# A change to a kernel

A Trainium2 kernel in raw Bass. Each change is traced through the code before it is run; then its result is given, and at the end why.

## The inputs

From the reference program:

~~~python
kernel_name = 'mk_prb_d2_jaxref_r8_d1cbe7'
~~~

The reference program's inputs, by name, type and shape:

~~~text
L0_attn_tokens: float32 [8, 512, 128]
L0_attn_wq: float32 [8, 128, 64]
L0_attn_wk: float32 [8, 128, 64]
L0_attn_wv: float32 [8, 128, 64]
L0_attn_wo: float32 [8, 64, 128]
L0_attn_w_lr: float32 [128, 2]
L0_attn_w_target: float32 [128, 128]
L0_attn_w_gates: float32 [128, 8]
L0_attn_rms_w: float32 [128]
L0_ffn_gate_w: float32 [16, 128]
L0_ffn_gate_bias: float32 [16]
L0_ffn_w1: float32 [16, 64, 128]
L0_ffn_w2: float32 [16, 128, 64]
L0_ffn_w3: float32 [16, 64, 128]
L0_ffn_ws1: float32 [64, 128]
L0_ffn_ws2: float32 [128, 64]
L0_ffn_ws3: float32 [64, 128]
L1_attn_Wq: float32 [128, 128]
L1_attn_Wk: float32 [128, 128]
L1_attn_Wv: float32 [128, 128]
L1_attn_Wo: float32 [128, 128]
L1_ffn_Wqkv: float32 [6, 128, 3072]
L1_ffn_q_scale: float32 [6, 64]
L1_ffn_k_scale: float32 [6, 64]
L1_ffn_Wo: float32 [6, 1024, 128]
L1_ffn_ln_g: float32 [6, 128]
L1_ffn_ln_b: float32 [6, 128]
L1_ffn_W1: float32 [6, 128, 682]
L1_ffn_b1: float32 [6, 682]
L1_ffn_W2: float32 [6, 341, 128]
L1_ffn_b2: float32 [6, 128]
~~~

## The kernel

This version passes the check below. Parts that the changes do not touch are left out, as marked.

~~~python
from contextlib import ExitStack
import numpy as np
import concourse.bass as bass
from concourse import mybir
F32 = mybir.dt.float32
BF16 = mybir.dt.bfloat16
ALU = mybir.AluOpType
ACT = mybir.ActivationFunctionType
AX = mybir.AxisListType
P = 128
D = 128
B, N = 8, 512
T = N // P
NEG = -1.0e30
BANKS, BANK = 8, 512
# ... lines 16 to 20 left out
HG = 4
DEPTH, HL, EL, WIN = 6, 16, 64, 32
INNER = HL * EL
PAIRSL = INNER // P
DI = int(D * 4 * 2 / 3)
CW = [114, 114, 113]
QK_SCALE = 8.0
# ... lines 28 to 33 left out
        self.at = {k: n + 1 for n, k in enumerate(self.keys)}
# ... lines 35 to 37 left out
    def prime(self, eng, but=0):
# ... lines 39 to 45 left out
    def wait(self, eng, it, key):
        if key not in self.past:
            eng.wait_ge(self.sem, self.value(it, key))
    def wait_before(self, eng, it, key):
        if key not in self.past:
            eng.wait_ge(self.sem, self.before(it, key))
    def done(self, ins, key):
        assert self.keys[self.sent % self.n] == key, (key, self.keys[self.sent % self.n])
        self.sent += 1
        ins.then_inc(self.sem, 1)
def settle(eng, passed):
    eng.sem_inc(passed, 1)
class Ring:
    def __init__(self, filled, slots, banks=BANKS):
        self.steps = Steps(filled, [key for key, _ in slots])
        self.banks = banks
        self.index = {key: n for n, (key, _) in enumerate(slots)}
        self.readers = [r for _, r in slots]
    def bank(self, key):
        return self.index[key] % self.banks
    def take(self, pe, it, key):
        n = self.index[key]
        if n >= self.banks:
            for steps, k in self.readers[n - self.banks]:
                steps.wait(pe, it, k)
        else:
            last = max(m for m in range(len(self.readers)) if m % self.banks == n % self.banks)
            for steps, k in self.readers[last]:
                steps.wait_before(pe, it, k)
        return self.bank(key)
# ... lines 76 to 92 left out
SUMS = 8
def by_vector(n):
    return n % T == 2
def causal_order(heads):
    units = units_of(heads)
    for n in range(len(units) + PV_LAG):
        if n < len(units):
            yield "score", n
        if n - TURN_LAG in range(len(units)):
# ... lines 102 to 108 stand in the diff
        yield
    yield from work
def project(t):
    return [("qk", t, j) for j in range(4)] + [("v", t, j) for j in range(2)]
# ... lines 113 to 123 stand in the diff
    at = [((n + 0.5) / len(x), key) for x in (a, b) for n, key in enumerate(x)]
    return [key for _, key in sorted(at, key=lambda p: p[0])]
# ... lines 126 to 132 stand in the diff
class Shared:
    def __init__(self, nc, ctx):
        def sb(name, shape, dt=F32):
            return ctx.enter_context(nc.sbuf_tensor(name, shape, dt))
# ... lines 137 to 143 stand in the diff
        self.state = sb("state", [P, B + 1, N + 1])
        self.psum = [ctx.enter_context(nc.psum_tensor(f"psum{b}", [P, BANK], F32)) for b in range(BANKS)]
def pass0(nc, io, sh, ctx):
    ident, identb, maskc, state, psum = sh.ident, sh.identb, sh.maskc, sh.state, sh.psum
    eps5, epst = sh.eps5, sh.epst
    def sb(name, shape, dt=F32):
        return ctx.enter_context(nc.sbuf_tensor(name, shape, dt))
    def sem(name):
        return ctx.enter_context(nc.semaphore(name))
# ... lines 153 to 159 stand in the diff
    rmsw, gbias = sb("rmsw", [P, 1]), sb("gbias", [P, EXPERTS])
    w1, w3 = sb("w1", [P, (EXPERTS + 1) * INTER]), sb("w3", [P, (EXPERTS + 1) * INTER])
    w2 = sb("w2", [P, CH0 + 1, D])
# ... lines 163 to 167 left out
    x, xn, tn = (sb(n, [P, T, D]) for n in ("x", "xn", "tn"))
    square = sb("square", [P, T, D])
    stats, mv = sb("stats", [P, T, 6]), sb("mv", [P, T, 2])
# ... lines 171 to 195 left out
    const_loaded, const_made, x_loaded, stored = sem("const_loaded"), sem("const_made"), sem("x_loaded"), sem("stored")
    measured = steps("measured", ["var1", "var", "ms"])
    normed = steps("normed", ["x1n", "xn", "tn"])
    maxed = steps("maxed", units)
    turned_v = steps("turned_v", [u for u in units if u[1] % 2 == 0])
    inverted = steps("inverted", units)
# ... lines 202 to 204 left out
    rooted = steps("rooted", ["rstd1", "rstd", "rrms"])
# ... lines 206 to 209 left out
    exped = steps("exped", units)
    turned_s = steps("turned_s", [u for u in units if u[1] % 2 == 1])
    silued = steps("silued", range(CH0 + 1))
    scaled = steps("scaled0", [u for u in units if not by_vector(u[1])])
    outs = steps("outs", [("a", p) for p in range(PAIRS0)] + [("b", 0)])
    link, rlink, passed = sem("link"), sem("rlink"), sem("passed")
# ... lines 216 to 234 left out
    ring = Ring(sem("filled"), slots, BANKS - 2)
# ... lines 236 to 245 left out
    with nc.Block() as block:
        @block.sync
        def _(sp):
# ... lines 249 to 253 left out
            sp.dma_start(tie16[:, :, :], io["tie16"].partition_broadcast(P)).then_inc(const_loaded, 16)
            sp.dma_start(tie4[:, :, :], io["tie4"].partition_broadcast(P)).then_inc(const_loaded, 16)
            sp.dma_start(w2[:, 0:CH0, :], io["w2"]).then_inc(const_loaded, 16)
            sp.dma_start(w2[0:INTER, CH0, :], io["ws2"]).then_inc(const_loaded, 16)
            def load_x(one):
                sp.dma_start(x[:, :, :], io["x"][one].rearrange("s (t p) d -> p (s t) d", p=P)).then_inc(x_loaded, 16)
            load_x(slice(0, 1))
            sp.sem_inc(stored, 16)
# ... lines 262 to 269 left out
            sp.wait_ge(stored, 16 * B + 16)
        @block.gpsimd
        def _(pool):
            for dst, value in ((eps5[:, :], 1e-5), (epst[:, :], float(np.finfo(np.float32).eps)),
                               (sh.lnt[:, :], LN_TINY_HALF), (qz[:, :, :], 0.0),
                               (v1z[:, :, :, :], 0.0), (state[:, :, :], 0.0)):
                nc.gpsimd.memset(dst, value).then_inc(const_made, 1)
# ... lines 277 to 283 stand in the diff
                    if by_vector(n):
                        continue
                    p = prob[:, n % PROBS, 0:(i + 1) * P]
                    inverted.wait(pool, it, (tag, n))
# ... lines 288 to 299 left out
        def _(pe):
# ... lines 301 to 303 left out
            pe.wait_ge(const_made, ALL_MADE)
            def take(it, key):
                return psum[ring.take(pe, it, key)]
# ... lines 307 to 314 left out
            def causal(it, tag, heads, q_of, k_of, v_of):
# ... lines 316 to 430 left out
            def copy(it, key, dst, src=None, scale=1.0):
                ps = full(it, key)
                copied.done(nc.scalar.activation(dst, ps[:, :] if src is None else src(ps), ACT.Copy, scale=scale),
                            key if key not in names else names[key])
# ... lines 435 to 511 left out
        def _(dve):
# ... lines 513 to 628 left out
            with dve.Fori(0, B) as it:
# ... lines 630 to 653 left out
                moved.done(V.tensor_tensor(sumout[:, :, :], ps[:, :].rearrange("p (t d) -> p t d", t=T), x1[:, :, :],
                                           ALU.add), "sum")
                chain.end()
def pass1(nc, io, sh, ctx):
# ... lines 658 to 664 stand in the diff
            return ctx.enter_context(nc.sbuf_tensor(name, shape, dt))
        self.wqkv, self.wol = sb("wqkv", [P, 3 * INNER]), sb("wol", [P, PAIRSL, D])
# ... lines 667 to 669 left out
        self.qks = sb("qks", [P, 2, EL])
        self.rot = sb("rot", [P, 4, T, EL])
        self.rots = sb("rots", [P, 4, T, EL])
        self.xw = sb("xw", [P, N + 1])
        self.xm = sb("xm", [P, N + 1])
# ... lines 675 to 690 stand in the diff
        self.x2, self.x2T = sb("x2", [P, T, D]), sb("x2T", [P, N])
# ... lines 692 to 706 stand in the diff
        found = lambda keys: [x for x in map(step_of, keys) if x is not None]
        keys = found(order)
        return Steps(sem(name), keys, set(found(BODY)) - set(keys))
    def place(*kinds, only=lambda where: True):
        return lambda key: key[1:] if key[0] in kinds and only(key[1:]) else None
# ... lines 712 to 715 left out
    scaled = sem("scaled")
    summed_rot = steps("summed_rot", place("qk"))
    rotated = Steps(sem("rotated"), [] if last_part else pieces, pieces if last_part else ())
    weighed = steps("weighed", place("s"))
    parts = steps("parts", place("qk"))
# ... lines 721 to 728 stand in the diff
    left = steps("left", last_of("y2", "state"))
    squared = steps("squared", place("qk"))
    vcopied = steps("vcopied", place("v"))
# ... lines 732 to 739 stand in the diff
    def readers(key):
        kind, at = key[0], key[1:]
        if kind == "qk":
            return [(squared, at)]
        if kind == "v":
            return [(vcopied, at)]
# ... lines 746 to 756 stand in the diff
            return [(mid, "xm")]
# ... lines 758 to 766 left out
    ring = Ring(sem("filledl"), [(key, readers(key)) for key in order])
    def wait_made(steps, eng, it, key, before):
# ... lines 769 to 776 stand in the diff
            def load_output(layer):
                sp.dma_start(wol[:, :, :], io["wol"][layer].rearrange("l (c p) d -> p (l c) d", p=P)).then_inc(o_loaded, 16)
            def load_ffn(layer):
                sp.dma_start(w1l[:, :], io["w1l"][layer].rearrange("l p n -> p (l n)")).then_inc(ffn_loaded, 16)
                for dst, name in ((lng, "lng"), (lnb, "lnb"), (b2l, "b2l")):
                    sp.dma_start(dst[:, :], io[name][layer].rearrange("l p -> p l")).then_inc(ffn_loaded, 16)
                at = 0
                for c, m in enumerate(CW):
                    sp.dma_start(w2l[0:m, c, :], io["w2l"][layer][:, at:at + m, :].rearrange("l p d -> p (l d)")
                                 ).then_inc(ffn_loaded, 16)
                    for a in range(2):
# ... lines 788 to 814 stand in the diff
            for s in (summed_rot, rotated, weighed):
                s.prime(pool)
            pool.sem_inc(scaled, 4)
            def work(it, s, key):
                kind, at = key[0], key[1:]
# ... lines 820 to 827 stand in the diff
                    for j in range(4):
                        ring.steps.wait(pool, it, ("t", (t - 1) % T, j))
# ... lines 830 to 836 stand in the diff
                        ring.steps.wait(pool, it, key)
# ... lines 838 to 856 stand in the diff
            with pool.Fori(0, DEPTH) as l:
# ... lines 858 to 869 stand in the diff
                        work(it, s, key)
# ... lines 871 to 880 stand in the diff
                    last = nc.tensor.matmul(ps[:, :], xw[:, t * P:(t + 1) * P], wqkv[:, col:col + BANK],
                                            start=True, stop=True)
                elif kind == "t":
                    wait_made(rotated, pe, it, at, t == T - 1)
# ... lines 885 to 925 stand in the diff
                    for c in range(PAIRSL):
                        last = nc.tensor.matmul(ps[:, :], wol[:, c, :], oTl[:, c, :],
                                                start=(c == 0), stop=(c == PAIRSL - 1))
                elif kind == "xt":
                    pe.wait_ge(ffn_loaded, rest_loads(l, s) * (16 * FFN_LOADS))
                    mid.wait(pe, it, "xm")
                    for c in range(T):
                        last = nc.tensor.transpose(ps[:, c * P:(c + 1) * P], xm[:, c * P:(c + 1) * P], ident[:, :])
                elif kind == "xn":
                    ffn.wait(pe, it, "x2")
                    for c in range(T):
                        last = nc.tensor.transpose(ps[:, c * P:(c + 1) * P], x2[:, c, :], ident[:, :])
                elif kind in ("gate", "up"):
                    if key == ("gate", 0):
                        ffn.wait(pe, it, "x2T")
                    col = (DI if kind == "gate" else 0) + sum(CW[:t])
                    last = nc.tensor.matmul(ps[0:CW[t], :], w1l[:, col:col + CW[t]], x2T[:, :], start=True, stop=True)
                else:
                    hidden.wait(pe, it, 2)
# ... lines 945 to 951 left out
            with pe.Fori(0, DEPTH) as l:
                with pe.Fori(0, B) as s:
                    it = l * B + s
                    pe.wait_ge(qkv_loaded, l * 48 + 48)
                    fetched.wait_before(pe, it, "xw")
                    for key in order:
# ... lines 958 to 972 stand in the diff
                    parts.wait(act, it, at)
                    n = 4 * t + at[1]
                    if n >= 2:
                        summed.wait(act, it, pieces[n - 2])
                    else:
# ... lines 978 to 984 stand in the diff
                        rooted.done(nc.scalar.activation(rn[:, t % 2, :], lns[:, :], ACT.Exp, scale=-0.5,
                                                         bias=sh.lnt[:, 0:1]), t)
# ... lines 987 to 1009 stand in the diff
                elif kind == "xt":
                    ffn.wait(act, it, "var")
                    chain.link(it, nc.scalar.activation(lnv[:, :], mv[:, :, 1], ACT.Ln, bias=sh.eps5[:, 0:1]))
                    rooted.done(nc.scalar.activation(rstd[:, :], lnv[:, :], ACT.Exp, scale=-0.5), "ffn")
                elif kind == "gate":
                    if t == 0:
                        act.wait_ge(ffn_loaded, rest_loads(l, s) * (16 * FFN_LOADS))
                    if t == 2:
                        hidden.wait(act, it, 0)
# ... lines 1019 to 1027 left out
            with act.Fori(0, DEPTH) as l:
                with act.Fori(0, B) as s:
                    it = l * B + s
                    for key in order:
                        read(it, l, s, key)
# ... lines 1033 to 1041 stand in the diff
            def unshift(ins_of, it_rows=((0, HALF, 0), (HALF, D, 1))):
                for a, b, d in it_rows:
                    last = ins_of(a, b, d)
                return last
            def sum_squares(it, piece):
                squared.wait(dve, it, piece)
# ... lines 1048 to 1057 stand in the diff
                if kind == "v" and at[1] == 0:
# ... lines 1059 to 1065 stand in the diff
                    j = at[1]
                    if t >= 2:
                        rotated.wait(dve, it, (t - 2, j))
# ... lines 1069 to 1095 stand in the diff
                        ALU.add)), "xm")
                elif kind == "xt":
# ... lines 1098 to 1104 left out
                    ffn.wait(dve, it, "var")
                    rooted.wait(dve, it, "ffn")
# ... lines 1107 to 1110 left out
                elif kind == "xn":
                    dve.wait_ge(ffn_loaded, rest_loads(l, s) * (16 * FFN_LOADS))
                    ffn.done(V.tensor_scalar(x2T[:, :], ps[:, :], lng[:, 0:1], lnb[:, 0:1], ALU.mult, ALU.add), "x2T")
                elif kind == "up":
                    m = CW[t]
                    gelued.wait(dve, it, t)
# ... lines 1117 to 1135 left out
def pass2(nc, io, sh, ctx):
    ident, state, psum = sh.ident, sh.state, sh.psum
    def sb(name, shape, dt=F32):
        return ctx.enter_context(nc.sbuf_tensor(name, shape, dt))
# ... lines 1140 to 1142 left out
    straight, turned, added, loaded, stored, passed = (sem(n) for n in ("straight", "turned", "added", "loaded",
                                                                         "stored2", "passed2"))
    tokens = "s (t p) d -> p (s t) d"
    with nc.Block() as block:
# ... lines 1147 to 1166 left out
        def _(pe):
# ... lines 1168 to 1175 left out
        def _(dve):
            dve.sem_inc(added, 1)
            with dve.Fori(0, B) as s:
# ... lines 1179 to 1181 left out
                nc.vector.tensor_tensor(out[:, :, :], psum[0][:, :].rearrange("p (t d) -> p t d", t=T), sums[:, :, :],
                                        ALU.add).then_inc(added, 1)
LINKS0 = 26
LINKS1 = 1
def build(nc, io):
    with ExitStack() as ctx:
        sh = Shared(nc, ctx)
# ... lines 1189 to 1194 left out
def rotary():
    f = np.float32
    half = np.arange(0, EL, 2, dtype=f)
# ... lines 1198 to 1202 left out
    power = (tok - N // 2) / (WIN // 2)
    scale = base[None, :] ** power[:, None].astype(np.float64)
# ... lines 1205 to 1218 stand in the diff
    a = {k: np.asarray(v) for k, v in inputs.items()}
    f = np.float32
    causal, window = masks()
    pick = np.zeros((EXPERTS, CH0, P), f)
    for e in range(EXPERTS):
        pick[e, e // 2, (e % 2) * INTER:(e % 2 + 1) * INTER] = 1.0
# ... lines 1225 to 1230 stand in the diff
        "x": a["L0_attn_tokens"],
        "wq0": flat(a["L0_attn_wq"]), "wk0": flat(a["L0_attn_wk"]), "wv0": flat(a["L0_attn_wv"]),
        "wo0": a["L0_attn_wo"].reshape(PAIRS0, P, D).transpose(1, 0, 2),
        "wgates": a["L0_attn_w_gates"], "wroute": a["L0_ffn_gate_w"].T,
        "rmsw": a["L0_attn_rms_w"].reshape(D, 1), "gbias": a["L0_ffn_gate_bias"],
        "w1": up(a["L0_ffn_w1"], a["L0_ffn_ws1"]), "w3": up(a["L0_ffn_w3"], a["L0_ffn_ws3"]),
# ... lines 1237 to 1243 stand in the diff
    arrays = {f"in_{k}": np.ascontiguousarray(v) for k, v in arrays.items()}
    nc = bacc.Bacc("TRN2", target_bir_lowering=False, num_devices=1)
    io = {k[3:]: nc.dram_tensor(k, v.shape, mybir.dt.from_np(v.dtype), kind="ExternalInput").ap()
          for k, v in arrays.items()}
    io["out"] = nc.dram_tensor("out", (B, N, D), F32, kind="ExternalOutput").ap()
    io["sums"] = nc.dram_tensor("sums", (B, N, D), F32, kind="Internal").ap()
# ... lines 1250 to 1252 left out
~~~

## The check

Each version is built for the chip and then run in the instruction-level simulator with its race detector on. The run must end, and the outputs must be finite and agree with the reference within bounds. A version can fail by a data race, a semaphore race, a deadlock, NaN or inf, wrong values, a read of memory that it has not written, or a refusal by the build. The simulator fills memory that was never written with NaN and refuses most reads of bytes that still belong to an earlier tile. The race detector takes semaphore waits and drains, with what follows from them, as order. Queue order serves between TensorE's matmuls and transposes, except in the row-tile case below; on another engine it does not order a compute instruction's write after an earlier compute instruction's read, whatever the distance. It also counts as data races, when nothing orders them, two engines on one PSUM bank and 32-partition quadrant, reads included; two matmuls from different row tiles of one tiling mode into one bank and quadrant; and two Pool instructions in which different Q7 cores both read or both write the same 16 partitions, the cores being counted from each operand's start partition. A wait on an engine's compute instruction covers its earlier compute instructions. Most reads of SBUF or PSUM bytes last written under another tensor's name are refused, padding included.

## Change 1, to the kernel above

~~~diff
--- before.py
+++ after.py
@@ -102,7 +102,9 @@
             yield "turn", n - TURN_LAG
         if n >= PV_LAG:
             yield "pv", n - PV_LAG
-SCORE_HEADS = [(0, 3), (3, 6), (6, 9), (9, 12), (12, 14), (14, 16)]
+PARITIES = 2
+WK = 2 * WIN
+MOVES = [6, 8, 8, 8]
 NEXT_AT = 8
 def later(n, work):
     for _ in range(n):
@@ -113,11 +115,11 @@
 def turn(t):
     return [("t", t, j) for j in range(4)]
 def score(t):
-    return [("s", t, g) for g in range(len(SCORE_HEADS))]
+    return [("s", t, p) for p in range(PARITIES)]
 def turn_probs(t):
-    return [("pt", t, k) for k in range(4)] + ([("pp", t)] if t else [])
+    return [("pt", t, k) for k in range(2)]
 def output(t):
-    return [("o", t, n) for n in range(2)]
+    return [("o", t, p) for p in range(PARITIES)]
 def hidden_chunks():
     return [(a, c) for c in range(3) for a in ("gate", "up")]
 def mix(a, b):
@@ -126,7 +128,7 @@
 BODY = (mix(project(0), turn(3) + turn_probs(2)) + score(3) + output(2)
         + mix(project(1), turn(0) + turn_probs(3)) + score(0) + output(3)
         + mix(project(2), turn(1) + [("y",)] + turn_probs(0)) + [("xt",)] + score(1) + output(0) + [("xn",)]
-        + mix(project(3), turn(2) + turn_probs(1)) + score(2)[:3] + hidden_chunks() + score(2)[3:] + output(1) + [("y2",)])
+        + mix(project(3), turn(2) + turn_probs(1)) + score(2) + hidden_chunks() + output(1) + [("y2",)])
 OF_LAST = (turn(3) + turn_probs(2) + score(3) + output(2) + turn_probs(3) + output(3)
            + [("y",), ("xt",), ("xn",)] + hidden_chunks() + [("y2",)])
 TRIPS = DEPTH * B
@@ -137,7 +139,7 @@
         self.ident = sb("ident", [P, P])
         self.identb = sb("identb", [P, P], BF16)
         self.maskc = sb("maskc", [P, P], BF16)
-        self.maskw = sb("maskw", [P, WIN + P], BF16)
+        self.maskw = sb("maskw", [P, 2, WK], BF16)
         self.eps5 = sb("eps5", [P, 1])
         self.epst = sb("epst", [P, 1])
         self.lnt = sb("lnt", [P, 1])
@@ -153,7 +155,7 @@
     def steps(name, keys):
         return Steps(sem(name), keys)
     GR = H0 + EXPERTS
-    maskc_f, maskw_f = sb("maskc_f", [P, P]), sb("maskw_f", [P, WIN + P])
+    maskc_f, maskw_f = sb("maskc_f", [P, P]), sb("maskw_f", [P, 2, WK])
     wq, wk, wv = (sb(n, [P, H0 * E0]) for n in ("wq", "wk", "wv"))
     wo = sb("wo", [P, PAIRS0, D])
     wgr = sb("wgr", [P, GR])
@@ -277,7 +279,7 @@
             pool.wait_ge(const_loaded, ALL_LOADED)
             nc.gpsimd.tensor_copy(identb[:, :], ident[:, :]).then_inc(const_made, 1)
             nc.gpsimd.tensor_copy(maskc[:, :], maskc_f[:, :]).then_inc(const_made, 1)
-            nc.gpsimd.tensor_copy(sh.maskw[:, :], maskw_f[:, :]).then_inc(const_made, 1)
+            nc.gpsimd.tensor_copy(sh.maskw[:, :, :], maskw_f[:, :, :]).then_inc(const_made, 1)
             scaled.prime(pool)
             def causal(it, tag, heads):
                 for n, (h, i) in enumerate(units_of(heads)):
@@ -658,7 +660,6 @@
     buf = Buffers(nc, ctx)
     transformer(nc, io, sh, buf, ctx, BODY)
     transformer(nc, io, sh, buf, ctx, OF_LAST)
-WK = WIN + P
 class Buffers:
     def __init__(self, nc, ctx):
         def sb(name, shape, dt=F32):
@@ -675,16 +676,16 @@
         self.sq = sb("sq", [P, 2, BANK])
         self.ss, self.ssc = sb("ss", [P, 2 * HL]), sb("ssc", [P, 2, 2 * HL])
         self.lns, self.rn = sb("lns", [P, 2 * HL]), sb("rn", [P, 2, 2 * HL])
-        self.cosd, self.sind = sb("cosd", [P, 2, 4, BANK]), sb("sind", [P, 2, 4, BANK])
+        self.cs = sb("cs", [P, 2, 4, 2, BANK])
         self.qk = sb("qk", [P, 4, BANK])
-        self.qzl = sb("qzl", [P, 2, HL, P])
-        self.kTl = sb("kTl", [P, PAIRSL, N])
-        self.vl = sb("vl", [P, T, INNER])
-        self.negmaxl = sb("negmaxl", [P, 2, HL])
-        self.probl = sb("probl", [P, 2, HL, WK])
-        self.pT = sb("pT", [P, HL, P])
-        self.pP = sb("pP", [P, HL, WIN])
-        self.suml, self.rs = sb("suml", [P, 2, HL]), sb("rs", [P, 2, HL])
+        self.qTl = sb("qTl", [P, 2, PAIRSL, P])
+        self.kTl = sb("kTl", [P, PAIRSL, WIN + N])
+        self.vl = sb("vl", [P, T, PARITIES, BANK])
+        self.vw = sb("vw", [P, 2, 3, BANK])
+        self.negmaxl = sb("negmaxl", [P, 2, PAIRSL, PARITIES])
+        self.probl = sb("probl", [P, 2, PAIRSL, PARITIES, WK])
+        self.pT = sb("pT", [P, PAIRSL, P])
+        self.suml, self.rs = sb("suml", [P, 2, PAIRSL, PARITIES]), sb("rs", [P, 2, PAIRSL, PARITIES])
         self.oTl = sb("oTl", [P, PAIRSL, N])
         self.stats, self.mv = sb("statsl", [P, T, 6]), sb("mvl", [P, T, 2])
         self.lnv, self.rstd = sb("lnvl", [P, T]), sb("rstdl", [P, T])
@@ -692,15 +693,16 @@
         self.gel, self.hf = sb("gel", [P, 2, N]), sb("hf", [P, 3, N])
         self.qkv_loaded, self.o_loaded, self.ffn_loaded, self.rot_loaded, self.made = (
             ctx.enter_context(nc.semaphore(n)) for n in ("qkv_loaded", "o_loaded", "ffn_loaded", "rot_loaded", "made"))
+        self.vmoved = [ctx.enter_context(nc.semaphore(f"vmoved{t}")) for t in range(T)]
 def transformer(nc, io, sh, buf, ctx, order):
     last_part = order is OF_LAST
     ident, identb, maskw, state, psum = sh.ident, sh.identb, sh.maskw, sh.state, sh.psum
     wqkv, wol, w1l, w2l, b1l, lng, lnb, b2l = buf.wqkv, buf.wol, buf.w1l, buf.w2l, buf.b1l, buf.lng, buf.lnb, buf.b2l
     qks, rot, rots, xw, xm, sq, ss, ssc = buf.qks, buf.rot, buf.rots, buf.xw, buf.xm, buf.sq, buf.ss, buf.ssc
-    lns, rn, cosd, sind, qk, qzl, kTl, vl = buf.lns, buf.rn, buf.cosd, buf.sind, buf.qk, buf.qzl, buf.kTl, buf.vl
-    negmaxl, probl, pT, pP, suml, rs, oTl, stats = buf.negmaxl, buf.probl, buf.pT, buf.pP, buf.suml, buf.rs, buf.oTl, buf.stats
+    lns, rn, cs, qk, qTl, kTl, vl, vw = buf.lns, buf.rn, buf.cs, buf.qk, buf.qTl, buf.kTl, buf.vl, buf.vw
+    negmaxl, probl, pT, suml, rs, oTl, stats = buf.negmaxl, buf.probl, buf.pT, buf.suml, buf.rs, buf.oTl, buf.stats
     mv, lnv, rstd, x2, x2T, gel, hf, qkv_loaded = buf.mv, buf.lnv, buf.rstd, buf.x2, buf.x2T, buf.gel, buf.hf, buf.qkv_loaded
-    o_loaded, ffn_loaded, rot_loaded, made = buf.o_loaded, buf.ffn_loaded, buf.rot_loaded, buf.made
+    o_loaded, ffn_loaded, rot_loaded, made, vmoved = buf.o_loaded, buf.ffn_loaded, buf.rot_loaded, buf.made, buf.vmoved
     def sem(name):
         return ctx.enter_context(nc.semaphore(name + ("_tail" if last_part else "")))
     def steps(name, step_of):
@@ -721,8 +723,9 @@
     summed = steps("summed", place("qk"))
     clamped = steps("clamped", lambda key: key[1] if key[0] == "v" and key[2] == 0 else None)
     maxed = steps("maxedl", place("s"))
-    turned_v = steps("turned_vl", place("pt", only=lambda where: where[1] % 2 == 0))
-    inverted = steps("invertedl", place("s"))
+    centered = steps("centered", place("s"))
+    totalled = steps("totalled", place("s"))
+    inverted = steps("invertedl", lambda key: key[1] if key[0] == "s" and key[2] == 1 else None)
     mid = steps("mid", last_of("y", "xm"))
     ffn = Steps(sem("ffn"), ["var", "x2", "x2T"])
     hidden = steps("hidden", lambda key: key[1] if key[0] == "up" else None)
@@ -732,8 +735,7 @@
     rooted = steps("rootedl", lambda key: "ffn" if key[0] == "xt" else key[1] if key[0] == "v" and key[2] == 1 else None)
     tcopied = steps("tcopied", place("t"))
     exped = steps("expedl", place("s"))
-    turned_s = steps("turned_sl", lambda key: (key[1], "pp") if key[0] == "pp" else
-                     key[1:] if key[0] == "pt" and key[2] % 2 else None)
+    turned = steps("turnedl", place("pt"))
     ocopied = steps("ocopied", place("o"))
     gelued = steps("gelued", lambda key: key[1] if key[0] == "gate" else None)
     link, rlink, passed = sem("linkl"), sem("rlinkl"), sem("passedl")
@@ -746,11 +748,9 @@
         if kind == "t":
             return [(tcopied, at)]
         if kind == "s":
-            return [(exped, at)]
+            return [(centered, at)]
         if kind == "pt":
-            return [(turned_s if at[1] % 2 else turned_v, at)]
-        if kind == "pp":
-            return [(turned_s, (at[0], "pp"))]
+            return [(turned, at)]
         if kind == "o":
             return [(ocopied, at)]
         if kind == "y":
@@ -769,8 +769,10 @@
         (steps.wait_before if before else steps.wait)(eng, it, key)
     rest_at = lambda l, s: bass.ds((s + B - 1) % B + 1 - (l * B + s + TRIPS - 1) // TRIPS, 1)
     rest_loads = lambda l, s: (l * B + s + B - 1) // B + 1
-    def keys0(t):
-        return (t * P - WIN, 0) if t else (0, WIN)
+    def values(t, w, p):
+        if (w, p) in ((1, 0), (3, 1)):
+            return vl[64 * p:64 * p + 64, t, p, :]
+        return vw[64 * p:64 * p + 64, t % 2, {0: 0, 2: 1}.get(w, 2), :]
     with nc.Block() as block:
         @block.sync
         def _(sp):
@@ -788,27 +790,56 @@
                         sp.dma_start(b1l[0:m, a, c:c + 1], io["b1l"][layer][:, a * DI + at:a * DI + at + m]
                                      .rearrange("l p -> p l")).then_inc(ffn_loaded, 16)
                     at += m
+            def load_qkv(layer):
+                sp.dma_start(wqkv[:, :], io["wqkv"][layer].rearrange("l p n -> p (l n)")).then_inc(qkv_loaded, 16)
+            def move_values(it, t):
+                vcopied.wait(sp, it, (t, 1))
+                ring.steps.wait(sp, it, ("o", (t + 2) % T, 1))
+                settle(sp, passed)
+                for p in range(PARITIES):
+                    r = 64 * p
+                    if t:
+                        sp.dma_start(vw[r:r + WIN, t % 2, 0, :], vl[P - WIN:P, t - 1, p, :]).then_inc(vmoved[t], 16)
+                    sp.dma_start(vw[r + WIN:r + WK, t % 2, 0, :], vl[0:WIN, t, p, :]).then_inc(vmoved[t], 16)
+                    sp.dma_start(vw[r:r + WK, t % 2, 1, :], vl[WIN:WIN + WK, t, p, :]).then_inc(vmoved[t], 16)
+                    other = 64 - r
+                    sp.dma_start(vw[r:r + WK, t % 2, 2, :], vl[other:other + WK, t, p, :]).then_inc(vmoved[t], 16)
             if last_part:
                 return
+            for t in range(T):
+                sp.sem_inc(vmoved[t], 16 * MOVES[t])
             sp.dma_start(rot[:, :, :, :], io["rot"]).then_inc(rot_loaded, 16)
             load_output(slice(0, 1))
             load_ffn(slice(0, 1))
+            load_qkv(slice(0, 1))
+            sp.wait_ge(made, 9)
             with sp.Fori(0, DEPTH) as l:
                 it = l * B
                 one = bass.ds(l, 1)
-                ring.steps.wait_before(sp, it, ("v", T - 1, 1))
-                settle(sp, passed)
-                sp.dma_start(wqkv[:, :], io["wqkv"][one].rearrange("l p n -> p (l n)")).then_inc(qkv_loaded, 16)
                 sp.wait_ge(scaled, l * 4 + 4)
                 settle(sp, passed)
                 sp.dma_start(qks[:, 0, :], io["qs"][one].to_broadcast([P, EL])).then_inc(qkv_loaded, 16)
                 sp.dma_start(qks[:, 1, :], io["ks"][one].to_broadcast([P, EL])).then_inc(qkv_loaded, 16)
+                move_values(it, 0)
+                move_values(it, 1)
                 ring.steps.wait(sp, it, ("y",))
                 settle(sp, passed)
                 load_output(one)
+                move_values(it, 2)
+                move_values(it, 3)
                 left.wait(sp, it, "state")
                 settle(sp, passed)
                 load_ffn(one)
+                with sp.Fori(1, B - 1) as s:
+                    for t in range(T):
+                        move_values(it + s, t)
+                for t in range(T - 1):
+                    move_values(it + B - 1, t)
+                ring.steps.wait(sp, it + B - 1, ("v", T - 1, 1))
+                settle(sp, passed)
+                load_qkv(bass.ds((l + 1) % DEPTH, 1))
+                move_values(it + B - 1, T - 1)
+            sp.wait_ge(qkv_loaded, DEPTH * 48 + 16)
         FFN_LOADS = 4 + 3 * 3
         @block.gpsimd
         def _(pool):
@@ -820,8 +851,10 @@
                 if kind == "qk":
                     t, j = at
                     parts.wait(pool, it, at)
-                    summed_rot.done(nc.gpsimd.tensor_tensor(cosd[:, t % 2, j, :], cosd[:, t % 2, j, :],
-                                                            sind[:, t % 2, j, :], ALU.add), at)
+                    halves = lambda a: a.rearrange("p (h two c) -> p h two c", two=2, c=EL // 2)
+                    own = halves(cs[:, t % 2, j, 0, :])
+                    summed_rot.done(nc.gpsimd.tensor_tensor(own, own, halves(cs[:, t % 2, j, 1, :])[:, :, ::-1, :],
+                                                            ALU.add), at)
                 elif kind == "v" and at[1] == 1:
                     t = at[0]
                     rooted.wait(pool, it, t)
@@ -830,7 +863,7 @@
                         summed_rot.wait(pool, it, (t, j))
                         rotated.done(nc.gpsimd.tensor_tensor(
                             qk[:, j, :].rearrange("p (h c) -> p h c", c=EL),
-                            cosd[:, t % 2, j, :].rearrange("p (h c) -> p h c", c=EL),
+                            cs[:, t % 2, j, 0, :].rearrange("p (h c) -> p h c", c=EL),
                             rn[:, t % 2, 8 * j:8 * j + 8].unsqueeze(2).to_broadcast([P, 8, EL]), ALU.mult), (t, j))
                     if t == T - 1:
                         left.wait_before(pool, it, "state")
@@ -838,19 +871,19 @@
                         settle(pool, passed)
                         fetched.done(nc.gpsimd.tensor_copy(
                             xw[:, :], state[:, bass.ds((s + 1) % B, 1), :].rearrange("p s n -> p (s n)")), "xw")
-                elif kind == "s":
-                    t, g = at
-                    a, b = SCORE_HEADS[g]
-                    _, c0 = keys0(t)
-                    inverted.wait(pool, it, at)
-                    p = probl[:, t % 2, a:b, c0:WK]
-                    weighed.done(nc.gpsimd.tensor_tensor(
-                        p, p, rs[:, t % 2, a:b].unsqueeze(2).to_broadcast([P, b - a, WK - c0]), ALU.mult), at)
+                elif kind == "s" and at[1] == 1:
+                    t = at[0]
+                    inverted.wait(pool, it, t)
+                    for k in range(2):
+                        p = probl[:, t % 2, 4 * k:4 * k + 4, :, :].rearrange("p c two k -> p (c two) k")
+                        r = rs[:, t % 2, 4 * k:4 * k + 4, :].rearrange("p c two -> p (c two)")
+                        weighed.done(nc.gpsimd.tensor_tensor(p, p, r.unsqueeze(2).to_broadcast([P, 8, WK]), ALU.mult), (t, k))
             if last_part:
                 for key in order:
                     work(0, 0, key)
                 return
-            for dst in (qzl[:, :, :, :], xm[:, :], qk[:, :, :], kTl[:, :, :], probl[:, :, :, :], vl[:, :, :], oTl[:, :, :]):
+            for dst in (qTl[:, :, :, :], xm[:, :], qk[:, :, :], kTl[:, :, :], probl[:, :, :, :, :], vl[:, :, :, :],
+                        vw[:, :, :, :], pT[:, :, :], oTl[:, :, :]):
                 nc.gpsimd.memset(dst, 0.0).then_inc(made, 1)
             nc.gpsimd.tensor_copy(xw[:, :], state[:, 0, :]).then_inc(fetched.sem, 1)
             pool.wait_ge(rot_loaded, 16)
@@ -858,12 +891,11 @@
                 pool.wait_ge(qkv_loaded, l * 48 + 48)
                 parts.wait_before(pool, l * B, pieces[-1])
                 for a in range(2):
-                    scale = qks[:, a, :].rearrange("p (two c) -> p two c", two=2)
-                    for b, own in ((2 * a, scale), (2 * a + 1, scale[:, ::-1, :])):
+                    scale = qks[:, a, :]
+                    for b in (2 * a, 2 * a + 1):
                         nc.gpsimd.tensor_tensor(
-                            rots[:, b, :, :].rearrange("p t (two c) -> p t two c", two=2),
-                            rot[:, b, :, :].rearrange("p t (two c) -> p t two c", two=2),
-                            own.unsqueeze(1).to_broadcast([P, T, 2, EL // 2]), ALU.mult).then_inc(scaled, 1)
+                            rots[:, b, :, :], rot[:, b, :, :],
+                            scale.unsqueeze(1).to_broadcast([P, T, EL]), ALU.mult).then_inc(scaled, 1)
                 with pool.Fori(0, B) as s:
                     it = l * B + s
                     for key in order:
@@ -871,10 +903,12 @@
         @block.tensor
         def _(pe):
             ring.steps.prime(pe)
-            pe.wait_ge(made, 7)
+            pe.wait_ge(made, 9)
             def fill(it, l, s, key):
+                kind, at = key[0], key[1:]
+                if kind in ("s", "o") and at[1] == 1:
+                    return
                 ps = psum[ring.take(pe, it, key)]
-                kind, at = key[0], key[1:]
                 t = at[0] if at else 0
                 if kind in ("qk", "v"):
                     col = (4 if kind == "v" else 0) * BANK + at[1] * BANK
@@ -885,41 +919,50 @@
                     for c in range(4):
                         last = nc.tensor.transpose(ps[:, c * P:(c + 1) * P], qk[:, at[1], c * P:(c + 1) * P], ident[:, :])
                 elif kind == "s":
-                    if at[1] == 0:
-                        tcopied.wait(pe, it, (t, 3))
-                    heads = range(*SCORE_HEADS[at[1]])
-                    k0, c0 = keys0(t)
-                    blocks = ps[:, 0:len(heads) * WK].rearrange("p (h k) -> p h k", k=WK)
-                    nc.tensor.matmul(blocks[:, :, c0:WK], identb[:, :],
-                                     maskw[:, c0:WK].unsqueeze(1).to_broadcast([P, len(heads), WK - c0]),
-                                     start=True, stop=False, skip_group_check=True)
-                    for n, h in enumerate(heads):
-                        last = nc.tensor.matmul(blocks[:, n, c0:WK], qzl[:, t % 2, h, :],
-                                                kTl[:, h // 2, k0:(t + 1) * P],
-                                                start=False, stop=(n == len(heads) - 1), skip_group_check=True)
+                    tcopied.wait(pe, it, (t, 3))
+                    banks = [ps, psum[ring.take(pe, it, ("s", t, 1))]]
+                    mask = sh.maskw[:, min(t, 1), :].unsqueeze(1).to_broadcast([P, PAIRSL, WK])
+                    for p in range(PARITIES):
+                        nc.tensor.matmul(banks[p][:, :].rearrange("p (c k) -> p c k", k=WK), identb[:, :], mask,
+                                         start=True, stop=False, skip_group_check=True)
+                    for c in range(PAIRSL):
+                        for w in range(4):
+                            for p in range(PARITIES):
+                                rows = slice(64 * p, 64 * p + 64)
+                                last = nc.tensor.matmul(
+                                    banks[p][WIN * w:WIN * w + WIN, c * WK:(c + 1) * WK],
+                                    qTl[rows, t % 2, c, WIN * w:WIN * w + WIN],
+                                    kTl[rows, c, t * P + WIN * w:t * P + WIN * w + WK],
+                                    start=False, stop=True, skip_group_check=True)
+                                if (c, w) == (PAIRSL - 1, 3):
+                                    ring.steps.done(last, ("s", t, p))
+                    return
                 elif kind == "pt":
-                    wait_made(weighed, pe, it, (t, next(g for g, (a, b) in enumerate(SCORE_HEADS) if b >= 4 * at[1] + 4)), t == 2)
+                    k = at[1]
+                    wait_made(weighed, pe, it, at, t == 2)
                     for c in range(4):
-                        last = nc.tensor.transpose(ps[:, c * P:(c + 1) * P], probl[:, t % 2, 4 * at[1] + c, WIN:WK], ident[:, :])
-                elif kind == "pp":
+                        last = nc.tensor.transpose(
+                            ps[:, c * P:(c + 1) * P],
+                            probl[:, t % 2, 4 * k + c, :, :].rearrange("p two k -> p (two k)"), ident[:, :])
+                elif kind == "o":
+                    turned.wait(pe, it, (t, 1))
+                    wait_made(vcopied, pe, it, (t, 1), t >= 2)
+                    pe.wait_ge(vmoved[t], (it + (1 if t >= 2 else 2)) * (16 * MOVES[t]))
+                    banks = [ps, psum[ring.take(pe, it, ("o", t, 1))]]
                     settle(pe, passed)
-                    for h in range(HL):
-                        last = nc.tensor.transpose(ps[0:WIN, h * WIN:(h + 1) * WIN], probl[0:WIN, t % 2, h, 0:WIN],
-                                                   ident[0:WIN, 0:WIN])
-                elif kind == "o":
-                    if at[1] == 0:
-                        turned_v.wait(pe, it, (t, 2))
-                        turned_s.wait(pe, it, (t, "pp" if t else 3))
-                        wait_made(vcopied, pe, it, (t, 1), t >= 2)
-                    for n, h in enumerate(range(8 * at[1], 8 * at[1] + 8)):
-                        half, col = slice(64 * (h % 2), 64 * (h % 2) + 64), n // 2 * P
-                        last = nc.tensor.matmul(ps[half, col:col + P], vl[:, t, h * EL:(h + 1) * EL], pT[:, h, :],
-                                                start=(n < 2), stop=(t == 0), skip_group_check=True)
-                    for n, h in enumerate(range(8 * at[1], 8 * at[1] + 8) if t else ()):
-                        half, col = slice(64 * (h % 2), 64 * (h % 2) + 64), n // 2 * P
-                        last = nc.tensor.matmul(ps[half, col:col + WIN], vl[P - WIN:P, t - 1, h * EL:(h + 1) * EL],
-                                                pP[P - WIN:P, h, :], start=False, stop=True, skip_group_check=True,
-                                                tile_position=(P - WIN, 64 * (h % 2)))
+                    for k in range(4):
+                        for w in range(4):
+                            for half in range(2):
+                                for p in range(PARITIES):
+                                    c = 2 * k + half
+                                    rows = slice(64 * p, 64 * p + 64)
+                                    last = nc.tensor.matmul(
+                                        banks[p][64 * half:64 * half + 64, k * P + WIN * w:k * P + WIN * w + WIN],
+                                        values(t, w, p)[:, c * EL:(c + 1) * EL], pT[rows, c, WIN * w:WIN * w + WIN],
+                                        start=True, stop=True, skip_group_check=True)
+                                    if (k, w, half) == (3, 3, 1):
+                                        ring.steps.done(last, ("o", t, p))
+                    return
                 elif kind == "y":
                     pe.wait_ge(o_loaded, rest_loads(l, s) * 16)
                     ocopied.wait(pe, it, (T - 1, 1))
@@ -958,15 +1001,20 @@
                         fill(it, l, s, key)
         @block.scalar
         def _(act):
-            for s in (squared, vcopied, rooted, tcopied, exped, turned_s, ocopied, gelued):
+            for s in (squared, vcopied, rooted, tcopied, exped, turned, ocopied, gelued):
                 s.prime(act)
-            act.wait_ge(made, 7)
+            act.wait_ge(made, 9)
             chain = Chain(act, rlink, 1 if last_part else T + 1)
             nc.scalar.preload_act_table_set(LN_EXP)
             def read(it, l, s, key):
                 kind, at = key[0], key[1:]
                 t = at[0] if at else 0
-                if kind in ("up", "y2", "y", "xn") or (kind == "pt" and at[1] % 2 == 0):
+                if kind in ("up", "y2", "y", "xn"):
+                    return
+                if kind == "s":
+                    centered.wait(act, it, at)
+                    x = probl[:, t % 2, :, at[1], :]
+                    exped.done(nc.scalar.activation(x, x, ACT.Exp), at)
                     return
                 ps = psum[ring.full(act, it, key)]
                 if kind == "qk":
@@ -978,7 +1026,7 @@
                         summed.wait_before(act, it, pieces[n - 2])
                     squared.done(nc.scalar.activation(sq[:, n % 2, :], ps[:, :], ACT.Square), at)
                 elif kind == "v":
-                    vcopied.done(nc.scalar.copy(vl[:, t, BANK * at[1]:BANK * (at[1] + 1)], ps[:, :]), at)
+                    vcopied.done(nc.scalar.copy(vl[:, t, at[1], :], ps[:, :]), at)
                     if at[1] == 1:
                         clamped.wait(act, it, t)
                         chain.link(it, nc.scalar.activation(lns[:, :], ssc[:, t % 2, :], ACT.Ln))
@@ -987,23 +1035,12 @@
                 elif kind == "t":
                     src = ps[:, :].rearrange("p (c n) -> p c n", n=P)
                     if at[1] < 2:
-                        dst = qzl[:, t % 2, 8 * at[1]:8 * at[1] + 8, :].rearrange("p (c two) n -> p c two n", two=2)
-                        nc.scalar.copy(dst[0:EL, :, 0, :], src[0:EL, :, :])
-                        last = nc.scalar.copy(dst[EL:P, :, 1, :], src[EL:P, :, :])
+                        last = nc.scalar.copy(qTl[:, t % 2, 4 * at[1]:4 * at[1] + 4, :], src)
                     else:
-                        last = nc.scalar.copy(kTl[:, 4 * at[1] - 8:4 * at[1] - 4, t * P:(t + 1) * P], src)
+                        last = nc.scalar.copy(kTl[:, 4 * at[1] - 8:4 * at[1] - 4, WIN + t * P:WIN + (t + 1) * P], src)
                     tcopied.done(last, at)
-                elif kind == "s":
-                    maxed.wait(act, it, at)
-                    _, c0 = keys0(t)
-                    for n, h in enumerate(range(*SCORE_HEADS[at[1]])):
-                        last = nc.scalar.activation(probl[:, t % 2, h, c0:WK], ps[:, n * WK + c0:(n + 1) * WK], ACT.Exp,
-                                                    bias=negmaxl[:, t % 2, h:h + 1], accum_out=suml[:, t % 2, h:h + 1])
-                    exped.done(last, at)
                 elif kind == "pt":
-                    turned_s.done(nc.scalar.copy(pT[:, 4 * at[1]:4 * at[1] + 4, :], ps[:, :].rearrange("p (h n) -> p h n", n=P)), at)
-                elif kind == "pp":
-                    turned_s.done(nc.scalar.copy(pP[P - WIN:P, :, :], ps[0:WIN, :].rearrange("p (h n) -> p h n", n=WIN)), (t, "pp"))
+                    turned.done(nc.scalar.copy(pT[:, 4 * at[1]:4 * at[1] + 4, :], ps[:, :].rearrange("p (h n) -> p h n", n=P)), at)
                 elif kind == "o":
                     ocopied.done(nc.scalar.copy(oTl[:, 4 * at[1]:4 * at[1] + 4, t * P:(t + 1) * P],
                                                 ps[:, :].rearrange("p (c n) -> p c n", n=P)), at)
@@ -1033,9 +1070,9 @@
                     chain.end()
         @block.vector
         def _(dve):
-            for s in (parts, summed, clamped, maxed, turned_v, inverted, mid, ffn, hidden, left):
+            for s in (parts, summed, clamped, maxed, centered, totalled, inverted, mid, ffn, hidden, left):
                 s.prime(dve)
-            dve.wait_ge(made, 7)
+            dve.wait_ge(made, 9)
             V = nc.vector
             chain = Chain(dve, link, LINKS1)
             HALF = D // 2
@@ -1048,10 +1085,14 @@
                 j = piece[1]
                 summed.done(V.tensor_reduce(ss[:, 8 * j:8 * j + 8], sq[:, j % 2, :].rearrange("p (h c) -> p h c", c=EL),
                                             AX.X, ALU.add), piece)
-            def invert(it, t, g):
-                a, b = SCORE_HEADS[g]
-                exped.wait(dve, it, (t, g))
-                inverted.done(V.reciprocal(rs[:, t % 2, a:b], suml[:, t % 2, a:b]), (t, g))
+            def center(it, t, p):
+                maxed.wait(dve, it, (t, p))
+                centered.done(V.tensor_tensor(
+                    probl[:, t % 2, :, p, :], psum[ring.bank(("s", t, p))][:, :].rearrange("p (c k) -> p c k", k=WK),
+                    negmaxl[:, t % 2, :, p].unsqueeze(2).to_broadcast([P, PAIRSL, WK]), ALU.add), (t, p))
+            def total(it, t, p):
+                exped.wait(dve, it, (t, p))
+                totalled.done(V.tensor_reduce(suml[:, t % 2, :, p], probl[:, t % 2, :, p, :], AX.X, ALU.add), (t, p))
             def read(it, l, s, key):
                 kind, at = key[0], key[1:]
                 t = at[0] if at else 0
@@ -1059,7 +1100,7 @@
                     sum_squares(it, (t, 3))
                     summed.wait(dve, it, (t, 3))
                     clamped.done(V.tensor_scalar(ssc[:, t % 2, :], ss[:, :], 1e-24, TINY, ALU.max, ALU.mult), t)
-                if kind in ("v", "t", "pp", "o", "gate") or (kind == "pt" and at[1] % 2):
+                if kind in ("v", "t", "pt", "o", "gate"):
                     return
                 ps = psum[ring.full(dve, it, key)]
                 if kind == "qk":
@@ -1069,27 +1110,22 @@
                     else:
                         rotated.wait_before(dve, it, (t + 2, j))
                     table = 2 * (j // 2)
-                    heads = ps[:, :].rearrange("p (h two c) -> p h two c", two=2, c=EL // 2)
-                    by_head = lambda a: a.rearrange("p (h c) -> p h c", c=EL)
-                    wide = lambda a: a.unsqueeze(1).to_broadcast([P, 8, EL])
-                    V.tensor_tensor(by_head(cosd[:, t % 2, j, :]), by_head(ps[:, :]), wide(rots[:, table, t, :]), ALU.mult)
-                    halves = lambda a: a.rearrange("p h (two c) -> p h two c", two=2)
-                    parts.done(V.tensor_tensor(halves(by_head(sind[:, t % 2, j, :])), heads[:, :, ::-1, :],
-                                               halves(wide(rots[:, table + 1, t, :])), ALU.mult), at)
+                    twice = ps[:, :].unsqueeze(1).to_broadcast([P, 2, BANK]).rearrange("p i (h c) -> p i h c", c=EL)
+                    by_head = rots[:, table:table + 2, t, :].unsqueeze(2).to_broadcast([P, 2, 8, EL])
+                    parts.done(V.tensor_tensor(cs[:, t % 2, j, :, :].rearrange("p i (h c) -> p i h c", c=EL),
+                                               twice, by_head, ALU.mult), at)
                     if j:
                         sum_squares(it, (t, j - 1))
                 elif kind == "s":
-                    _, c0 = keys0(t)
-                    a, b = SCORE_HEADS[at[1]]
-                    nh = b - a
-                    blocks = ps[:, 0:nh * WK].rearrange("p (h k) -> p h k", k=WK)
-                    maxed.done(V.tensor_reduce(negmaxl[:, t % 2, a:b], blocks[:, :, c0:WK], AX.X, ALU.max, negate=True), at)
-                    if at[1]:
-                        invert(it, t, at[1] - 1)
-                    if at[1] == len(SCORE_HEADS) - 1:
-                        invert(it, t, at[1])
-                elif kind == "pt":
-                    turned_v.done(V.tensor_copy(pT[:, 4 * at[1]:4 * at[1] + 4, :], ps[:, :].rearrange("p (h n) -> p h n", n=P)), at)
+                    maxed.done(V.tensor_reduce(negmaxl[:, t % 2, :, at[1]], ps[:, :].rearrange("p (c k) -> p c k", k=WK),
+                                               AX.X, ALU.max, negate=True), at)
+                    if at[1] == 1:
+                        for p in range(PARITIES):
+                            center(it, t, p)
+                        for p in range(PARITIES):
+                            total(it, t, p)
+                        totalled.wait(dve, it, (t, 1))
+                        inverted.done(V.reciprocal(rs[:, t % 2, :, :], suml[:, t % 2, :, :]), t)
                 elif kind == "y":
                     mid.done(unshift(lambda a, b, d: V.tensor_tensor(
                         xm[a:b, d:N + d], ps[a:b, :], state[a:b, rest_at(l, s), d:N + d].rearrange("p s n -> p (s n)"),
@@ -1205,14 +1241,16 @@
     scale = np.concatenate([scale, scale], -1)
     cos, sin = np.cos(freqs), np.sin(freqs)
     sin[:, :EL // 2] *= -1
-    tables = np.stack([QK_SCALE * cos * scale, QK_SCALE * sin * scale, cos / scale, sin / scale])
+    of_source = lambda a: np.concatenate([a[:, EL // 2:], a[:, :EL // 2]], -1)
+    tables = np.stack([QK_SCALE * cos * scale, of_source(QK_SCALE * sin * scale), cos / scale, of_source(sin / scale)])
     return np.ascontiguousarray(tables.reshape(4, T, P, EL).transpose(2, 0, 1, 3).astype(f))
 def masks():
     q, k = np.arange(P)[:, None], np.arange(P)[None, :]
     causal = np.where(k <= q, 0.0, NEG)
-    r = np.arange(WIN + P)[None, :] - WIN
-    window = np.where((r <= q) & (q <= r + WIN), 0.0, NEG)
-    return causal.astype(np.float32), window.astype(np.float32)
+    r, own = np.arange(WK)[None, :], q % WIN
+    later = np.where((own <= r) & (r <= own + WIN), 0.0, NEG)
+    first = np.where((q < WIN) & (r < WIN), NEG, later)
+    return causal.astype(np.float32), np.stack([first, later], 1).astype(np.float32)
 def kernel(**inputs):
     from concourse import bacc
     from concourse.bass_utils import run_bass_kernel_spmd
@@ -1225,6 +1263,10 @@
     earlier = lambda n: np.tril(np.ones((n, n), f), -1)
     flat = lambda w: w.transpose(1, 0, 2).reshape(D, H0 * E0)
     up = lambda w, shared: np.concatenate([w.reshape(EXPERTS * INTER, D), shared], 0).T
+    by_parity = lambda w: w.reshape(DEPTH, D, PAIRSL, PARITIES, EL).transpose(0, 1, 3, 2, 4).reshape(DEPTH, D, INNER)
+    wqkv = a["L1_ffn_Wqkv"]
+    wqkv = np.concatenate([wqkv[:, :, :2 * INNER], by_parity(wqkv[:, :, 2 * INNER:])], -1)
+    wol = a["L1_ffn_Wo"].reshape(DEPTH, PAIRSL // 2, 2, PARITIES, EL, D).transpose(0, 3, 1, 2, 4, 5).reshape(DEPTH, INNER, D)
     arrays = {
         "ident": np.eye(P, dtype=f), "maskc": causal, "maskw": window, "sel": pick,
         "tie16": earlier(EXPERTS), "tie4": earlier(GROUPS), "rot": rotary(),
@@ -1237,7 +1279,7 @@
         "w2": a["L0_ffn_w2"].transpose(0, 2, 1).reshape(CH0, P, D).transpose(1, 0, 2), "ws2": a["L0_ffn_ws2"].T,
         "wq1": a["L1_attn_Wq"].T, "wk1": a["L1_attn_Wk"].T, "headmask": np.repeat(np.eye(H1, dtype=f), E1, axis=0),
         "wv1": a["L1_attn_Wv"].T, "wo1": a["L1_attn_Wo"].T,
-        "wqkv": a["L1_ffn_Wqkv"], "qs": a["L1_ffn_q_scale"], "ks": a["L1_ffn_k_scale"], "wol": a["L1_ffn_Wo"],
+        "wqkv": wqkv, "qs": a["L1_ffn_q_scale"], "ks": a["L1_ffn_k_scale"], "wol": wol,
         "lng": a["L1_ffn_ln_g"], "lnb": a["L1_ffn_ln_b"], "w1l": a["L1_ffn_W1"], "b1l": a["L1_ffn_b1"],
         "w2l": a["L1_ffn_W2"], "b2l": a["L1_ffn_b2"],
     }
~~~

### Trace

1. Hunks in order.
 - Constants: `PARITIES`, `WK = 64`, `MOVES = [6, 8, 8, 8]`. Scores now come per parity, `pp` goes, `score(2)` is no longer split.
 - `maskw` becomes `[P, 2, WK]`.
 - Buffers: `cs` replaces `cosd`/`sind`; `qTl` replaces `qzl`; `kTl` gains 32 columns; `vl` is split by parity; `vw` is new; `pP` goes; four semaphores `vmoved[t]` are new.
 - Steps: `centered`, `totalled`, `turned` are added; `inverted` is per tile.
 - SP: `load_qkv` and `move_values` are added.
 - Pool: rotation through `cs`, weighing in two halves, nine memsets.
 - PE: `s` and `o` fill two banks at once.
 - ACT: exp in place in SBUF, plain `qTl` copy.
 - DVE: max, center, total, reciprocal.
 - Host: tables, masks, `by_parity`, `wol` permuted.

2. Space. In fp32 words per partition: `cs` is 8192, as `cosd` plus `sind` were. `qTl` saves 2048, `probl` saves 3072 and `pP` 512; `vw` adds 3072 and `kTl` 256. The total shrinks.

3. Are score windows right? `kTl` column `t*P + WIN*w` is key t*128+32w-32. Tile 3, w=3 ends at 384+96+64 = 544 = WIN+N, in bounds. Columns 0..31 stay zero from the memset, and `first` masks r<32 for q<32. A query with offset `own` allows own<=r<=own+32, which is its own key and 32 earlier ones. Correct.

4. Score PSUM. The mask matmul covers 8*64 = 512 columns of each bank with `start=True`, setting its bits; the small matmuls add with `start=False`. Parity p uses rows 64p only and writes `banks[p]` only, so within one tile's score fill two row tiles of one mode never share a bank. `done` fires for p=0 and then p=1, matching the key order. The second key returns early from `fill`, so nothing is counted twice.

5. Output values. w=1,p=0 takes `vl[0:64]`; w=3,p=1 takes `vl[64:128]`; slot 0 holds 32 previous and 32 own rows; slot 1 rows 32..95; slot 2 the other half (p=0: 64..127, p=1: 0..63). All match the windows. At t=0 the upper part of slot 0 is stale but finite (memset first, later old data), and its probabilities are 0. Each `o` matmul is a whole K=64 product with `start=True`, and the clear touches bits, not data. `oTl` chunk 4p+k, row 64*half+e is head 2(2k+half)+p, and the `wol` transpose gives the same order.

6. Softmax chain. DVE max writes `negmaxl`; `center` waits `maxed` and reads PSUM; ACT waits `centered`; `total` waits `exped`; the reciprocal waits `totalled` (t,1), covering p=0; Pool waits `inverted`. Does reuse of slot t%2 race? `score(0)` comes after `turn_probs(2)` on PE, `score(2)` after `turn_probs(0)`; DVE waits on the later fill, and PE had waited on `weighed`. That closes `probl`, `rs`, `suml` and `negmaxl`. The ring reader of `s` is `centered`, after both PSUM reads.

7. Does holding exp until both parities are filled stall? ACT at s0 waits for `centered`, which needs only PE's s1 and DVE. PE takes both banks on readers of entries eight places earlier. No cycle.

8. Rotation. `cs[...,1]` holds x[c'] times sin at the swapped place, and Pool adds it reversed: x[swap]*sin[c]. The scale is indexed by source in both tables, as required. DVE's wait on `rotated` of t-2 covers Pool's earlier reads of `cs`. Patterns have three free dimensions, as the old `halves` ones had.

9. `made`: qTl, xm, qk, kTl, probl, vl, vw, pT, oTl are nine memsets, and every wait is for 9. `pT` is rewritten only after PE's earlier `o`, through the fill of `pt`.

10. Counts of `vmoved`. t=0 issues 3 DMAs per parity, 6; the others 8. SP primes 16*MOVES[t].
 - Trip 0: `o(2)` waits for 1*128, the prime, and reads zeros. `o(0)` waits for 2*96, the prime plus its own moves.
 - Trip 5: `o(3)` waits for 6*128: the prime plus trips 0..4. Its data is from trip 4. Correct.
 - Reuse: move(t) waits `("o", (t + 2) % T, 1)`, the last reader of the slot. `vl` of tile t-1 is rewritten only after PE passed `vmoved[t]`: v(1) follows `output(2)`, v(2) follows `output(3)`.

11. SP order. Per layer: scales, move 0, move 1, wait y, `load_output`, move 2, move 3, `left`. Move 1 needs v(1) and o(3), both before y; `o(0)` needs move 0. No cycle. `load_qkv` follows the last v of trip 8l+7, and the count reaches (l+1)*48 with the scales. The final total DEPTH*48+16 is right.

12. The tail. `transformer(..., OF_LAST)` runs `output(2)` and `output(3)` on data that SP moved in trip 47. Which count does PE ask for there? Step semaphores carry `_tail` and start afresh, and Pool runs `work(0, 0, key)`; PE's tail call is left out, but its waits on the fresh `ffn` and `ocopied` fit only it=0. `vmoved`, however, lives in `buf` and has no fresh copy. So `pe.wait_ge(vmoved[t], (it + 1) * (16 * MOVES[t]))` asks for 128, while the value needed is 49*128 = 6272. The SP prime before trip 0 already met 128.

13. Does something else wait for those DMAs? In trip 47 SP issues move 2, later `load_qkv`, then move 3, then `sp.wait_ge(qkv_loaded, DEPTH * 48 + 16)`. That wait covers the weight load, issued before move 3. The Trainium skill's DMA page says two DMAs are not ordered by a queue, and only the full semaphore count shows landed data. No wait in the loop reaches 6272: trip 47's own `o(3)` asked for 48*128. `vcopied` is in `past` for the tail, so it makes no wait there and does not order the DMA. Closing the block may line up the engines, but an engine that has issued a DMA has not finished it, and the printed lines show no DMA wait there. By contrast the tail's `o_loaded` count comes from `l`, so it can reach 7 loads.

14. Consequence: PE's tail matmuls read `vw[:, 0]` (t=2) and `vw[:, 1]` (t=3), written by SP DMAs of trip 47, with no wait between. The bytes will probably have landed in simulated time, since turns, scores and transposes come first, so values would look right. The race detector judges by order, not time.

15. Weighing. The loop itself holds; the data layout, PSUM use and counts close. The fault met first is the unordered DMA write against the tail's matmul read of `vw`. Doubt remains over what the block's end guarantees about DMAs, and over the left-out PE call. The forecast is a data race.

Verdict before the run: it fails with a data race (chance of passing: 33 in 100).

### Result

The version failed with a data race.

~~~text
RaceCondition: Single-core race (core 0)
READ(vw) without proper synchronization with prior op WRITE(vw) that updates vmoved3 to 6160, but this READ only waited on vmoved3 >= 6144. The prior op is SDMA packets on HWDGE queue of SP (qSPDynamicHW) engines 0,1,2,3,4,5,6,7,8,9,10,11,12,13,14,15 (#1590 on engine 0).
Prior Instruction I-5157 :  SP DMACopy out=[dt.float32@vw_set+1536:[[3072, 32], [1, 512]]] in=[dt.float32@vl_set+395264:[[4096, 32], [1, 512]]] queue=qSPDynamicHW mode=Copy oob_is_err=True cce_op=AluOpType.bypass single_packet=False ant_dge_precooked=False  update:S[vmoved3]+=16
Current Instruction I-7390 :  PE Matmult out=[dt.float32@psum4_set:[[512, 64], [1, 32]]] in=[dt.float32@pT_set:[[1024, 64], [1, 32]], dt.float32@vw_set+1536:[[3072, 64], [1, 64]]] start_tensor_calc=True stop_tensor_calc=True tile_size=(64, 64) tile_position=(0, 0) 
~~~

## Trying a fix

Steps 12 and 13 found it: 6144 is the loop's own wait, 48*128, and 6160 is the first DMA of trip 47's move of tile 3. The tail's wait for 128 adds nothing. PE must wait for 49*128 = 6272, whatever `it` its fresh step semaphores use.

~~~diff
--- before.py
+++ after.py
@@ -948,5 +948,6 @@
                     turned.wait(pe, it, (t, 1))
                     wait_made(vcopied, pe, it, (t, 1), t >= 2)
-                    pe.wait_ge(vmoved[t], (it + (1 if t >= 2 else 2)) * (16 * MOVES[t]))
+                    trips = TRIPS if last_part else it
+                    pe.wait_ge(vmoved[t], (trips + (1 if t >= 2 else 2)) * (16 * MOVES[t]))
                     banks = [ps, psum[ring.take(pe, it, ("o", t, 1))]]
                     settle(pe, passed)
~~~

The tail holds only output tiles 2 and 3, so both waits become 6272. That is the prime of 128 plus 48 trips of 128, every increment there is, so the wait is exact and can be met: SP's moves depend on loop steps alone. Loop counts and space stay as they were. The remaining risk is a fault later in the tail or in `pass2`, or values outside the bounds, which the race hid. A pass is likely. Chance of passing: 86 in 100.

The patched version passed the check.

The run confirms that a tail wait for 6272 closes the race; it was not run on a chip. The patch cures the fault and keeps every move. For tile 2 it likely repeats order that existed, and no run tested that wait alone. "The tail's wait for 128" rests on PE's left-out tail call; the patch does not. A wait for the full `vmoved` counts after SP's loop would likely serve too.

## Why change 1 failed

The deciding rule is the message's, and the Trainium skill's DMA page agrees: only the full semaphore count shows that the data has landed. Before the change no DMA stood here: ACT copied the values into `vl` and PE multiplied straight from it, so the end of the loop's block was likely order enough. On a chip nothing in the printed lines holds PE until the last move has landed, so the tail could multiply old values; not run.

The trace in hindsight. Steps 12 and 13 decided it.

Step 14 goes too far with "`vw[:, 0]` (t=2)" having "no wait between". Trip 47's move 2 is issued before `load_qkv`, whose full count SP awaits. The DMA page says each engine's semaphore increment lands after that engine's earlier writes, so move 2 is likely covered; the message names only `vmoved3`, although the tail runs `output(2)` first.

The tail's `it` of 0 and the block's end rested on left-out lines. The failing run settles that the block's end does not order the last move. The patched version asks for the larger count on both tiles.

To carry over. When a loop and a tail share a DMA semaphore while the other step counts start afresh, compute the tail's wait value against the semaphore's running total. Check also which DMAs are issued after the last one awaited.
